# A change to a kernel

A Trainium2 kernel in raw Bass. Each change is traced through the code before it is run; then its result is given, and at the end why.

## The inputs

From the reference program:

~~~python
kernel_name = 'mk_adj_preln_d2_adj_r2_84d26c'
_drawn_inputs = setup_inputs
def setup_inputs(seed: int=0):
    np.random.seed(seed)
    _w = jnp.asarray
    def _rec_inputs():
        import jax
        import jax.numpy as jnp
        _gk = jax.random.key(seed)
        x = -0.0005207 + 1.001 * jax.random.normal(jax.random.fold_in(_gk, 1), (4096, 128), jnp.float32)
        _a = jax.random.bernoulli(jax.random.fold_in(_gk, 2), 0.00195312, (4096, 4096))
        _a = jnp.logical_or(_a, jnp.swapaxes(_a, -1, -2))
        _a = jnp.logical_or(_a, jnp.eye(4096, dtype=bool))
        adj = _a.astype(jnp.int32)
        return (x, adj)
    x, adj = _rec_inputs()
    def _L0_gnn_setup():
        import math
        import jax, jax.numpy as jnp
        import numpy as np
        N = 4096
        F_IN = 128
        F_OUT = 128
        key = jax.random.key(seed)
        ks = jax.random.split(key, 9)
        s = 1.0 / math.sqrt(F_IN)
        return {'x': jax.random.normal(ks[0], (N, F_IN), dtype=jnp.float32), 'adj': jax.random.randint(ks[1], (N, N), 0, 2, dtype=jnp.int32), 'Wq': jax.random.uniform(ks[2], (F_OUT, F_IN), jnp.float32, -s, s), 'bq': jax.random.uniform(ks[3], (F_OUT,), jnp.float32, -s, s), 'Wk': jax.random.uniform(ks[4], (F_OUT, F_IN), jnp.float32, -s, s), 'bk': jax.random.uniform(ks[5], (F_OUT,), jnp.float32, -s, s), 'Wv': jax.random.uniform(ks[6], (F_OUT, F_IN), jnp.float32, -s, s), 'bv': jax.random.uniform(ks[7], (F_OUT,), jnp.float32, -s, s)}
    _L0_gnn_all = _L0_gnn_setup()
    _L0_gnn_in = {k: v for k, v in _L0_gnn_all.items() if k in ('Wq', 'bq', 'Wk', 'bk', 'Wv', 'bv')}
    del _L0_gnn_all
    def _L1_gnn_setup():
        import jax, jax.numpy as jnp
        import numpy as np
        NEG_INF = -9000000000000000.0
        key = jax.random.key(seed)
        k1, k2, k3, k4 = jax.random.split(key, 4)
        N, F = (4096, 128)
        node = jax.random.normal(k1, (N, F), dtype=jnp.float32)
        adj = jax.random.randint(k2, (N, N), 0, 2, dtype=jnp.int32)
        W = jax.random.normal(k3, (F, F), dtype=jnp.float32) * (1.0 / np.sqrt(F))
        a = jax.random.normal(k4, (2 * F, 1), dtype=jnp.float32) * (1.0 / np.sqrt(F))
        return {'node': node, 'adj': adj, 'W': W, 'a': a}
    _L1_gnn_all = _L1_gnn_setup()
    _L1_gnn_in = {k: v for k, v in _L1_gnn_all.items() if k in ('W', 'a')}
    del _L1_gnn_all
    return {'x': x, 'adj': adj, 'L0_gnn_Wq': _L0_gnn_in['Wq'], 'L0_gnn_bq': _L0_gnn_in['bq'], 'L0_gnn_Wk': _L0_gnn_in['Wk'], 'L0_gnn_bk': _L0_gnn_in['bk'], 'L0_gnn_Wv': _L0_gnn_in['Wv'], 'L0_gnn_bv': _L0_gnn_in['bv'], 'L1_gnn_W': _L1_gnn_in['W'], 'L1_gnn_a': _L1_gnn_in['a']}
def setup_inputs(seed=0):
    import zlib
    import numpy as np
    out = dict(_drawn_inputs(seed))
    spreads = {}
    factors = {'L0_gnn_Wq': 5.81, 'L0_gnn_bq': 8.0, 'L0_gnn_Wk': 5.347, 'L0_gnn_bk': 8.0}
    for name, (base, spread) in spreads.items():
        noise = np.random.default_rng([zlib.crc32(name.encode()), seed]).standard_normal(out[name].shape)
        drawn = base * np.exp(spread * noise) if base else spread * noise
        out[name] = jnp.asarray(drawn.astype(out[name].dtype))
    for name, factor in factors.items():
        out[name] = (out[name] * factor).astype(out[name].dtype)
    return out
~~~

## The kernel

This version passes the check below. Parts that the changes do not touch are left out, as marked.

~~~python
from contextlib import ExitStack
import concourse.bass as bass
from concourse import mybir
DT = mybir.dt
F32, F32R, BF16, FP8, I32, U32, U16, U8 = DT.float32, DT.float32r, DT.bfloat16, DT.float8e4, DT.int32, DT.uint32, DT.uint16, DT.uint8
ALU = mybir.AluOpType
ACT = mybir.ActivationFunctionType
AX = mybir.AxisListType
N = 4096
D = 128
T = N // D
NC = T // 4
PART = 1024
NP = N // PART
NEG = -9000000000000000.0
LEAK = 0.01
EPS = 1e-5
LOWEST = -3.4028235e38
# ... lines 19 to 21 left out
class Steps:
    def __init__(self, eng, sem, base=0):
        self.eng, self.sem, self.base, self.n = eng, sem, base, 0
# ... lines 25 to 27 left out
    def wait(self):
        self.eng.wait_ge(self.sem, self.base + self.n)
# ... lines 30 to 32 left out
def wait(eng, sem, value):
    if not isinstance(value, int) or value > 0:
        eng.wait_ge(sem, value)
def low_half(words):
    return words.bitcast(BF16)[:, 0::2]
def high_half(words):
    return words.bitcast(BF16)[:, 1::2]
def norm_and_project(nc, tag, ident, eps, x_sb, stats, xc, hT, hooks, jobs, job_sems, x_in=None):
    def sem(name):
        return ctx.enter_context(nc.semaphore(f"{tag}_{name}"))
# ... lines 43 to 45 left out
    with ExitStack() as ctx:
# ... lines 47 to 56 left out
        bn, moments, root, rstd, shift = (stats[k] for k in ("bn", "moments", "root", "rstd", "shift"))
# ... lines 58 to 64 left out
        def _(act):
# ... lines 66 to 74 left out
            def normalise(c):
                act.wait_ge(inverse_ready, c + 1)
                for t in range(4 * c, 4 * c + 4):
                    last = nc.scalar.activation(xc[:, t, :], x_sb[:, t, :], ACT.Identity, bias=shift[:, t:t + 1],
                                                scale=rstd[:, t:t + 1])
                last.then_inc(h_ready, 1)
# ... lines 81 to 102 left out
        def _(dve):
            steps = Steps(dve, own)
            hook("vector", dve, steps)
            def moments_of(c):
                dve.wait_ge(x_in[c], 16)
                for t in range(4 * c, 4 * c + 4):
                    last = nc.vector.bn_stats(bn[:, t, :], x_sb[:, t, :])
                steps.do(last)
                for t in range(4 * c, 4 * c + 4):
                    last = nc.vector.bn_aggr(moments[:, t, :], bn[:, t, :])
                last.then_inc(var_ready, 1)
            def all_moments():
# ... lines 115 to 121 left out
                nc.vector.scalar_tensor_tensor(out=var, in0=var, scalar=1.0 / D, in1=root[:],
                                               op0=ALU.mult, op1=ALU.add).then_inc(var_ready, 1)
            def inverse(c):
# ... lines 125 to 127 left out
                if x_in:
                    nc.vector.scalar_tensor_tensor(out=shift[:, cs], in0=moments[:, cs, 0], scalar=-1.0, in1=rstd[:, cs],
                                                   op0=ALU.mult, op1=ALU.mult).then_inc(inverse_ready, 1)
            def normalise(c):
                for t in range(4 * c, 4 * c + 4):
                    last = nc.vector.tensor_scalar(xc[:, t, :], x_sb[:, t, :], moments[:, t, 0:1], rstd[:, t:t + 1],
                                                   ALU.subtract, ALU.mult)
                last.then_inc(h_ready, 1)
# ... lines 136 to 184 left out
def build(nc, x, adj, wq, bq, wk, bk, wv, bv, w1, a1, out):
# ... lines 186 to 189 left out
    with ExitStack() as whole:
        def sb(ctx, name, shape, dt):
            return ctx.enter_context(nc.sbuf_tensor(name, shape, dt))
        def pb(ctx, name, shape, dt=F32):
            return ctx.enter_context(nc.psum_tensor(name, shape, dt))
        def sem(name):
            return whole.enter_context(nc.semaphore(name))
        ident = sb(whole, "ident", [D, D], F32)
        ones = sb(whole, "ones", [D, D], F32)
        eps = sb(whole, "eps", [D, 1], F32)
        w_next = sb(whole, "w_next", [D, D], F32)
        wa = sb(whole, "wa", [D, 2], F32)
        wa_rep = sb(whole, "wa_rep", [D, D], F32)
        bv_rep = sb(whole, "bv_rep", [D, D], F32)
        x_sb = sb(whole, "x_sb", [D, T, D], F32)
        stats = dict(bn=sb(whole, "bn", [D, T, 6], F32), moments=sb(whole, "moments", [D, T, 2], F32),
                     root=sb(whole, "root", [D, T], F32), rstd=sb(whole, "rstd", [D, T], F32), shift=sb(whole, "shift", [D, T], F32))
        row_max = sb(whole, "row_max", [D, 4, NP], F32)
        neg_max = sb(whole, "neg_max", [D, 4], F32)
        row_sum = sb(whole, "row_sum", [D, 4, NP], F32)
        pool_gate = sb(whole, "pool_gate", [D, 5], F32)
        table_gate = sb(whole, "table_gate", [D, 3], F32)
        gate = sb(whole, "gate", [D, 4 * NP + 1], F32)
        inv_sum = sb(whole, "inv_sum", [D, 2], F32)
        const_ready, loaded, x_in = sem("const_ready"), sem("weights_loaded"), [sem(f"x_in{c}") for c in range(NC)]
        turn_done, turn_read = sem("weight_turned"), sem("turned_copied")
        extras_done, vectors_in = sem("extras_done"), sem("vectors_loaded")
        adj_in = [sem("adj_in_even"), sem("adj_in_odd")]
        words_in = [sem("words_in_even"), sem("words_in_odd")]
        def use_table(n, function):
            nc.scalar.activation(table_gate[:, n:n + 1], eps[:], function)
# ... lines 221 to 228 stand in the diff
                xc = sb(c1, "xc", [D, T, D], F32)
                hT = sb(c1, "hT", [D, N], F32)
                raw = [sb(c1, f"raw_w{i}", [D, D], F32) for i in range(3)] + [w_next]
                turned = [sb(c1, f"turned_w{i}", [D, D], F32) for i in range(4)]
                a_cols = sb(c1, "a_cols", [D, 2], F32)
                bias = sb(c1, "bias", [D, 3], F32)
                bv_row = sb(c1, "bv_row", [1, D], F32)
                pw = pb(c1, "pw", [D, 512])
                def load_x(sp):
                    for c in range(NC):
                        sp.dma_start(x_sb[:, 4 * c:4 * c + 4, :].rearrange("p (g k) f -> p g k f", k=2), x_tiles[c]).then_inc(x_in[c], 16)
                    sp.wait_ge(loaded, 16 * len(weights))
                    for b in range(2):
                        sp.dma_start(adj_sb[b][:], adj_tiles[0, b // 2, b % 2]).then_inc(adj_in[b], 16)
                def constants(pool):
                    pool.memset(eps[:], EPS).then_inc(const_ready, 1)
                    pool.memset(ident[:], 0.0).then_inc(const_ready, 1)
                    pool.wait_ge(const_ready, 2)
                    pool.affine_select(out=ident[:], in_=ident[:], compare_op=ALU.not_equal, fill=1.0, base=0,
                                       pattern=[[-1, D]], channel_multiplier=1).then_inc(const_ready, 1)
                    pool.memset(ones[:], 1.0).then_inc(const_ready, 1)
                    for dst, src in vectors:
                        pool.dma_start(dst, src).then_inc(vectors_in, 16)
# ... lines 252 to 254 left out
                           (bv_row[:], bv.rearrange("(o f) -> o f", o=1)),
                           (a_cols[:, 0:1], a1[0:D, :]), (a_cols[:, 1:2], a1[D:2 * D, :])]
                def load_weights(act):
                    act.wait_ge(const_ready, 1)
                    use_table(0, ACT.Sqrt)
                    for dst, src in weights:
                        act.dma_start(dst, src).then_inc(loaded, 16)
# ... lines 262 to 267 stand in the diff
                        nc.vector.tensor_copy(turned[i][:], pw[:, D * i:D * i + D]).then_inc(turn_read, 1)
                def constants_in(pe):
                    pe.wait_ge(const_ready, 4)
                def turn_weights(pe):
                    pe.wait_ge(loaded, 16 * len(weights))
                    for i in range(4):
                        last = nc.tensor.transpose(pw[:, D * i:D * i + D], raw[i][:], ident[:])
# ... lines 275 to 280 left out
                def copy_extras(dve, steps):
                    dve.wait_ge(extras_done, 1)
                    steps.do(nc.vector.tensor_copy(wa[:], pw[:, 0:2]))
                    nc.vector.tensor_copy(bv_rep[:], pw[:, D:2 * D])
                    nc.vector.tensor_scalar(wa_rep[:], ident[:], 0.0, wa[:, 0:1], ALU.mult, ALU.add)
                def cols(c):
                    return slice(512 * c, 512 * c + 512)
                def by_tile(ps):
# ... lines 289 to 299 stand in the diff
                    return nc.scalar.activation(k_hi[:, cols(c)], ps[:], ACT.Identity, bias=bias[:, 1:2])
                def k_low(ps, c):
                    return nc.vector.scalar_tensor_tensor(out=k_lo[:, cols(c)], in0=ps[:], scalar=bias[:, 1:2],
                                                          in1=k_hi[:, cols(c)].bitcast(F32), op0=ALU.add, op1=ALU.subtract)
                def v_product(ps, c):
                    for b in range(4):
# ... lines 306 to 308 left out
                def v_high(ps, c):
                    return nc.scalar.activation(v_parts[:, 4 * c:4 * c + 4, 0, :], by_tile(ps), ACT.Copy)
                def v_low(ps, c):
                    return nc.vector.tensor_tensor(v_parts[:, 4 * c:4 * c + 4, 1, :], by_tile(ps),
                                                   v_parts[:, 4 * c:4 * c + 4, 0, :], ALU.subtract)
                norm_and_project(nc, "first", ident, eps, x_sb, stats, xc, hT,
# ... lines 315 to 329 stand in the diff
            STEPS = 3
# ... lines 331 to 357 stand in the diff
                        wait(sp, bytes_ready, 4 * c + b - 1)
                        sp.dma_start(adj_sb[b % 2][:], adj_tiles[c, b // 2, b % 2]).then_inc(adj_in[b % 2], 16)
# ... lines 360 to 399 stand in the diff
                        steps.do(nc.gpsimd.tensor_tensor(att_exp[:], att_exp[:], ones[:], ALU.subtract))
# ... lines 401 to 441 stand in the diff
                        nc.scalar.activation(att_neg[:], att[:], ACT.Relu, scale=-1.0).then_inc(att_cut, 1)
                        nc.scalar.activation(att_pos[:], att[:], ACT.Relu)
                        act.wait_ge(att_cut, s + 1)
                        nc.scalar.activation(att_exp[:], att_neg[:], ACT.Exp, scale=-1.0).then_inc(att_exp_ready, 1)
                    copy_q(0, 0)
# ... lines 447 to 509 stand in the diff
                    def moments_of(s):
                        last = s if isinstance(s, int) else bass.ds(s, 1)
                        xs, bn = x_sb[:, last], stats["bn"][:, last]
# ... lines 513 to 555 stand in the diff
                            col = slice(PART * k + 512 * h, PART * k + 512 * h + 512)
                            o = ps_s[k % 2][:, 512 * h:512 * h + 512]
                            nc.tensor.matmul(o, q[:, 0, :], k_hi[:, col], start=True, stop=False)
# ... lines 559 to 613 stand in the diff
            neg_s2 = sb(second, "neg_s2", [D, T], F32)
            s1_row = sb(second, "s1_row", [D, N], F32)
            v1 = [sb(second, f"v1_{i}", [D, T, D + 1], F32) for i in range(2)]
            h_sum = sb(second, "h_sum", [D, D], F32)
            top = sb(second, "top", [D, 2], F32)
            top_turned = sb(second, "top_turned", [2, 1], F32)
# ... lines 620 to 625 left out
            def sign_bytes(par, src, t):
                return nc.scalar.activation(by_key_tile(lower[par], t), src.rearrange("p (s i) -> p s i", s=4), ACT.Sign,
                                            bias=s_col[:, t, 1:2], saturate=False)
# ... lines 629 to 631 left out
            def load_mask(sp, g, b, par):
                dst = upper[par][:, PART * b:PART * b + PART].bitcast(BF16).rearrange("w (c i) -> w c i", i=D)
                sp.dma_start(dst, mask_dram[g, b], transpose=True).then_inc(words_in[par], 16)
# ... lines 635 to 637 left out
            def cut_lower(par, b):
                up, low = (m[par][:, PART * b:PART * b + PART] for m in (upper, lower))
                return nc.vector.scalar_tensor_tensor(out=low, in0=low, scalar=4, in1=up, op0=ALU.logical_shift_right,
                                                      op1=ALU.bitwise_and)
            def cut_upper(par, b):
                up, low = (m[par][:, PART * b:PART * b + PART] for m in (upper, lower))
                return nc.vector.tensor_tensor(up, up, low, ALU.bitwise_xor)
            signs_ready, scaled_ready, lower_ready, parts_ready = (
                sem("signs_ready"), sem("mask_scaled"), sem("lower_part_ready"), sem("mask_cut"))
            with ExitStack() as c3:
# ... lines 648 to 652 left out
                high_out, product_read = sem("second_high_out"), sem("second_product_read")
                top_ready, top_t, top_d, top_b = sem("top_ready"), sem("top_turned"), sem("top_diag_ready"), sem("top_spread")
                def first_masks(sp):
# ... lines 656 to 658 left out
                    for g in range(2):
                        sp.wait_ge(words_in[g], 64)
# ... lines 661 to 672 left out
                def weigh(ps, c):
                    nc.vector.tensor_scalar(neg_s2[:, 4 * c:4 * c + 4], s_col[:, 4 * c:4 * c + 4, 1], -1.0, None, ALU.mult)
                    for i in range(2):
                        w = v1[i][:, 4 * c:4 * c + 4, D]
                        last = nc.vector.scalar_tensor_tensor(out=v1[i][:, 4 * c:4 * c + 4, 0:D], in0=chunk(h_sb, c), scalar=0.0,
# ... lines 678 to 707 left out
                def find_top(dve, steps):
# ... lines 709 to 715 left out
                    nc.vector.tensor_scalar(hT_diag[:], ident[:], hT_total[:], None, ALU.mult).then_inc(top_ready, 1)
# ... lines 717 to 724 left out
                    nc.vector.tensor_scalar(top_diag[:], ident[0:2, 0:2], top_turned[:], None, ALU.mult).then_inc(top_d, 1)
# ... lines 726 to 741 left out
            prep_exp, ac_ready = sem("prep_exponents"), sem("ac_ready")
            row_copied, strip_done = sem("row_copied"), sem("strip_summed")
# ... lines 744 to 750 left out
            with ExitStack() as c4:
# ... lines 752 to 764 left out
                ps_t = [pb(c4, f"g_ps_t{i}", [D, 512]) for i in range(2)]
                ps_a = pb(c4, "g_ps_acc", [D, 2, D])
                s2_row = s1_row
                acc_g = sums[0][:, 0].rearrange("p f k -> p (f k)")[:, 0:2 * D].rearrange("p (k f) -> p k f", k=2)
                scores = big[0][:].bitcast(F32)
# ... lines 770 to 791 left out
                def _(sp):
                    def fast(sp):
                        def store(g, b):
                            sp.wait_ge(epi2, 4 * g + b + 1)
                            sp.dma_start(out_tiles[g, b // 2, b % 2], res[b % 2][:]).then_inc(stored[b % 2], 16)
# ... lines 797 to 825 left out
                def _(dve):
# ... lines 827 to 886 left out
                    def general(dve):
# ... lines 888 to 902 left out
                        def strip(s):
                            steps = Steps(dve, g_own, G_STEPS * s)
                            dve.wait_ge(g_adj, 16 * s + 16)
                            src = adj_g.rearrange("p (g w k) -> p g k w", w=D, k=2)
# ... lines 907 to 915 left out
                            for k in range(NP):
                                part = slice(PART * k, PART * k + PART)
# ... lines 918 to 937 left out
                def _(act):
                    def fast(act):
# ... lines 940 to 950 left out
                        def body(g, par, more=True):
                            if more:
                                act.wait_ge(signs_ready, g + 1)
                                src = (slice(512 * (g + 1), 512 * (g + 2)) if isinstance(g, int) else bass.ds(g * 512 + 512, 512))
# ... lines 955 to 972 left out
                    def general(act):
                        nc.scalar.activation(h_parts[:, :, 0, :], h_sb[:], ACT.Relu).then_inc(g_high, 1)
                        def strip(s):
                            act.wait_ge(g_max, s + 1)
                            nc.scalar.activation(scores, scores, ACT.Exp, bias=neg_max[:, 0:1],
                                                 accum_out=row_sum[:, 0, 0:1]).then_inc(g_exp, 1)
# ... lines 979 to 990 left out
                def _(pe):
# ... lines 992 to 1006 left out
                    def general(pe):
# ... lines 1008 to 1011 left out
                        def strip(s):
                            pe.wait_ge(g_split, s + 1)
                            wait(pe, g_acc, s)
                            for j in range(NC + 1):
                                if j < NC:
                                    wait(pe, g_pT, 8 * s + j - 1)
                                    for i in range(4):
                                        col = 512 * j + D * i
# ... lines 1020 to 1048 left out
~~~

## The check

Each version is built for the chip and then run in the instruction-level simulator with its race detector on. The run must end, and the outputs must be finite and agree with the reference within bounds. A version can fail by a data race, a semaphore race, a deadlock, NaN or inf, wrong values, a read of memory that it has not written, or a refusal by the build. The simulator fills memory that was never written with NaN and refuses most reads of bytes that still belong to an earlier tile.

## Change 1, to the kernel above

~~~diff
--- before.py
+++ after.py
@@ -221,8 +221,8 @@
         with ExitStack() as first:
             k_hi = sb(first, "k_hi", [D, N], F32R)
             k_lo = sb(first, "k_lo", [D, N], F32R)
-            q_hi = sb(first, "q_hi", [D, N], F32)
-            q_lo = sb(first, "q_lo", [D, N], F32)
+            q_sb = sb(first, "q_sb", [D, N], F32)
+            ident_half = sb(first, "ident_half", [D, D], BF16)
             v_parts = sb(first, "v_parts", [D, T, 2, D], BF16)
             adj_sb = [sb(first, f"adj_sb{i}", [D, N], I32) for i in range(2)]
             with ExitStack() as c1:
@@ -262,6 +262,7 @@
                 def copy_turned(dve, steps):
                     dve.wait_ge(vectors_in, 16 * len(vectors))
                     nc.vector.tensor_scalar(bias[:, 2:3], bias[:, 0:1], float(D) ** -0.5, None, ALU.mult)
+                    nc.vector.tensor_copy(ident_half[:], ident[:])
                     dve.wait_ge(turn_done, 1)
                     nc.vector.tensor_scalar(turned[0][:], pw[:, 0:D], float(D) ** -0.5, None, ALU.mult).then_inc(turn_read, 1)
                     for i in range(1, 4):
@@ -289,11 +290,8 @@
                     return ps[:].rearrange("p (t f) -> p t f", f=D)
                 def q_product(ps, c):
                     return nc.tensor.matmul(ps[:], turned[0][:], hT[:, cols(c)], start=True, stop=True)
-                def q_high(ps, c):
-                    return nc.scalar.activation(q_hi[:, cols(c)].bitcast(F32R), ps[:], ACT.Identity, bias=bias[:, 2:3])
-                def q_low(ps, c):
-                    return nc.vector.scalar_tensor_tensor(out=q_lo[:, cols(c)], in0=ps[:], scalar=bias[:, 2:3],
-                                                          in1=q_hi[:, cols(c)], op0=ALU.add, op1=ALU.subtract)
+                def q_copy(ps, c):
+                    return nc.vector.tensor_scalar(q_sb[:, cols(c)], ps[:], bias[:, 2:3], None, ALU.add)
                 def k_product(ps, c):
                     return nc.tensor.matmul(ps[:], turned[1][:], hT[:, cols(c)], start=True, stop=True)
                 def k_high(ps, c):
@@ -315,15 +313,17 @@
                                  dict(sync=load_x, gpsimd=constants, scalar=load_weights, vector_early=copy_turned,
                                       tensor=constants_in, tensor_early=turn_weights, tensor_end=extras,
                                       vector_end=copy_extras),
-                                 [(q_product, q_high, q_low), (k_product, k_high, k_low), (v_product, v_high, v_low)],
+                                 [(k_product, k_high, k_low), (v_product, v_high, v_low), (q_product, None, q_copy)],
                                  (sem("first_high_out"), sem("first_product_read")), x_in)
             mask_ready = sem("mask_ready")
-            q_ready, s_ready, masked = sem("q_strip_ready"), sem("scores_ready"), sem("scores_masked")
-            max_ready, exp_done, low_ready = sem("max_ready"), sem("exp_done"), sem("pT_low_ready")
-            t_done, pT_ready, pv_done = sem("p_transposed"), sem("pT_ready"), sem("pv_done")
+            q_ready, q_low_ready = sem("q_strip_ready"), sem("q_low_ready")
+            s_ready, masked = sem("scores_ready"), sem("scores_masked")
+            max_ready, exp_done, low_done = sem("max_ready"), sem("exp_done"), sem("low_parts_made")
+            t_done, hiT_ready, pv_done = sem("high_parts_turned"), sem("hiT_ready"), sem("pv_done")
+            lowT_in = [sem(f"low_parts_turned{k}") for k in range(NP)]
             acc_out, att_ready, att_exp_ready, epi_done = (
                 sem("acc_out"), sem("att_ready"), sem("att_exp_ready"), sem("epilogue_done"))
-            att_cut = sem("att_cut")
+            att_cut, turn_gate = sem("att_cut"), sem("low_turn_gate")
             own, pool_own = sem("vector_steps"), sem("pool_steps")
             gate_ready = sem("pool_gate_ready")
             bytes_ready, m_stored = sem("mask_bytes_ready"), [sem("even_masks_stored"), sem("odd_masks_stored")]
@@ -331,27 +331,36 @@
             with ExitStack() as c2:
                 mask = [sb(c2, f"mask_neg{i}", [D, N], BF16) for i in range(2)]
                 scores = [sb(c2, f"scores{i}", [D, N], F32) for i in range(2)]
-                pT_high = [sb(c2, f"pT_high{i}", [D, 512], BF16) for i in range(4)]
-                pT_low = [sb(c2, f"pT_low{i}", [D, 512], BF16) for i in range(4)]
+                hiT = [sb(c2, f"hiT{i}", [D, PART], BF16) for i in range(NP)]
+                low = sb(c2, "low", [D, N], BF16)
+                lowT = sb(c2, "lowT", [D, T, D], BF16)
                 q_strip = [sb(c2, f"q_strip{i}", [D, 2, D], F32R) for i in range(2)]
                 acc_sb = sb(c2, "acc_sb", [D, 2, D], F32)
                 att = sb(c2, "att", [D, D], F32)
                 att_pos = sb(c2, "att_pos", [D, D], F32)
                 att_neg = sb(c2, "att_neg", [D, D], F32)
                 att_exp = sb(c2, "att_exp", [D, D], F32)
+                mask_bytes = [sb(c2, f"mask_bytes{i}", [D, N], U8) for i in range(2)]
                 ps_s = [pb(c2, f"ps_s{i}", [D, PART]) for i in range(2)]
-                ps_t = [pb(c2, f"ps_t{i}", [D, 512]) for i in range(3)]
-                ps_a = pb(c2, "ps_acc", [D, 2, D])
-                mask_bytes = [sb(c2, f"mask_bytes{i}", [D, N], U8) for i in range(2)]
+                ps_t = [pb(c2, f"ps_t{i}", [D, PART], BF16) for i in range(2)]
+                ps_a = [pb(c2, f"ps_acc{i}", [D, 512]) for i in range(2)]
                 block = c2.enter_context(nc.Block())
+                def part(k):
+                    return slice(PART * k, PART * k + PART)
+                def has(c, b, off):
+                    return not isinstance(c, int) or 0 <= 4 * c + b + off < T
+                def at(c, b, off):
+                    return (c + (b + off) // 4, (b + off) % 4)
+                def strip_cols(n):
+                    return bass.ds(n * D, D) if not isinstance(n, int) else slice(n * D, n * D + D)
                 def all_periods(eng, period):
                     for b in range(4):
-                        period(0, b, 2)
+                        period(0, b)
                     with eng.Fori(1, NC - 1) as c:
                         for b in range(4):
-                            period(c, b, 2)
+                            period(c, b)
                     for b in range(4):
-                        period(NC - 1, b, min(3 - b, 2))
+                        period(NC - 1, b)
                 @block.sync
                 def _(sp):
                     def load(c, b):
@@ -360,40 +369,68 @@
                     def store(c, b):
                         sp.wait_ge(bytes_ready, 4 * c + b + 1)
                         sp.dma_start(mask_dram[c, b], mask_bytes[b % 2][:].bitcast(BF16)).then_inc(m_stored[b % 2], 16)
+                    def turn_low(c, b, k):
+                        s = 4 * c + b
+                        sp.wait_ge(low_done, 4 * s + k + 1)
+                        sp.sem_inc(turn_gate, 1)
+                        if not (isinstance(s, int) and s == 0):
+                            sp.wait_ge(pv_done, 8 * s + 2 * k - 6)
+                            sp.sem_inc(turn_gate, 1)
+                        sp.dma_start(lowT[:, 8 * k:8 * k + 8, :], low[:, part(k)], transpose=True).then_inc(lowT_in[k], 16)
                     load(0, 2)
                     store(0, 0)
                     load(0, 3)
                     store(0, 1)
-                    with sp.Fori(1, NC) as c:
-                        for b in range(4):
-                            load(c, b)
-                            store(c - 1 if b < 2 else c, (b + 2) % 4)
-                    store(NC - 1, 2)
-                    store(NC - 1, 3)
+                    turn_low(0, 0, 0)
+                    turn_low(0, 0, 1)
+                    def period(c, b):
+                        turn_low(c, b, 2)
+                        turn_low(c, b, 3)
+                        if has(c, b, 4):
+                            load(*at(c, b, 4))
+                        if has(c, b, 2):
+                            store(*at(c, b, 2))
+                        if has(c, b, 1):
+                            turn_low(*at(c, b, 1), 0)
+                            turn_low(*at(c, b, 1), 1)
+                    all_periods(sp, period)
                     for b in range(2):
                         sp.wait_ge(m_stored[b], 16 * T // 2)
                 @block.gpsimd
                 def _(pool):
                     nc.gpsimd.memset(pool_gate[:, 0:1], 0.0).then_inc(gate_ready, 1)
                     pool.wait_ge(gate_ready, 1)
+                    def pass_gate(b):
+                        nc.gpsimd.tensor_tensor(pool_gate[:, 1 + b:2 + b], pool_gate[:, 0:1], pool_gate[:, 0:1], ALU.add)
                     def make_bytes(c, b):
                         s = 4 * c + b
                         pool.wait_ge(adj_in[b % 2], 32 * c + 16 * (b // 2 + 1))
-                        if not (isinstance(c, int) and s < 2):
+                        if not (isinstance(s, int) and s < 2):
                             pool.wait_ge(m_stored[b % 2], 16 * (s // 2) if isinstance(s, int) else 32 * c + 16 * (b // 2))
                         if not isinstance(s, int):
-                            nc.gpsimd.tensor_tensor(pool_gate[:, 1 + b:2 + b], pool_gate[:, 0:1], pool_gate[:, 0:1], ALU.add)
-                        nc.gpsimd.tensor_scalar(mask_bytes[b % 2][:], adj_sb[b % 2][:], 1.0, 0.0, ALU.min, ALU.max).then_inc(bytes_ready, 1)
+                            pass_gate(b)
+                        for k in range(NP):
+                            last = nc.gpsimd.tensor_scalar(mask_bytes[b % 2][:, part(k)], adj_sb[b % 2][:, part(k)], 1.0, 0.0,
+                                                           ALU.min, ALU.max)
+                        last.then_inc(bytes_ready, 1)
                     def make_mask(c, b):
                         s = 4 * c + b
                         pool.wait_ge(bytes_ready, s + 1)
-                        if not (isinstance(c, int) and s < 2):
+                        if not (isinstance(s, int) and s < 2):
                             pool.wait_ge(masked, 4 * (s - 2) + 4)
                         if not isinstance(s, int):
-                            nc.gpsimd.tensor_tensor(pool_gate[:, 1 + b:2 + b], pool_gate[:, 0:1], pool_gate[:, 0:1], ALU.add)
-                        out = mask[b % 2][:].rearrange("p (g k w) -> p g k w", w=D, k=2)
-                        src = mask_bytes[b % 2][:].rearrange("p (g w k) -> p g k w", w=D, k=2)
-                        nc.gpsimd.tensor_scalar(out, src, -NEG, NEG, ALU.mult, ALU.add).then_inc(mask_ready, 1)
+                            pass_gate(b)
+                        for k in range(NP):
+                            out = mask[b % 2][:, part(k)].rearrange("p (g k w) -> p g k w", w=D, k=2)
+                            src = mask_bytes[b % 2][:, part(k)].rearrange("p (g w k) -> p g k w", w=D, k=2)
+                            nc.gpsimd.tensor_scalar(out, src, -NEG, NEG, ALU.mult, ALU.add).then_inc(mask_ready, 1)
+                    def q_low(c, b):
+                        s = 4 * c + b
+                        pool.wait_ge(q_ready, s + 1)
+                        if not isinstance(s, int):
+                            pass_gate(b)
+                        nc.gpsimd.tensor_tensor(q_strip[b % 2][:, 1, :], q_sb[:, strip_cols(s)],
+                                                q_strip[b % 2][:, 0, :].bitcast(F32), ALU.subtract).then_inc(q_low_ready, 1)
                     def add_elu(s):
                         steps = Steps(pool, pool_own, 2 * s)
                         pool.wait_ge(att_exp_ready, s + 1)
@@ -401,41 +438,44 @@
                         steps.do(nc.gpsimd.tensor_tensor(att_exp[:], att_exp[:], att_pos[:], ALU.add))
                         xs = x_sb[:, s, :] if isinstance(s, int) else x_sb[:, bass.ds(s, 1), :].rearrange("p o f -> p (o f)")
                         nc.gpsimd.tensor_tensor(xs, xs, att_exp[:], ALU.add).then_inc(epi_done, 1)
+                    q_low(0, 0)
+                    q_low(0, 1)
                     for b in range(3):
                         make_bytes(0, b)
                         if b < 2:
                             make_mask(0, b)
-                    def period(c, b, ahead):
-                        last = isinstance(c, int) and c == NC - 1
-                        if not (isinstance(c, int) and 4 * c + b < 2):
-                            add_elu(4 * c + b - 2)
-                        if not (last and b > 1):
-                            make_mask(c + (b + 2) // 4, (b + 2) % 4)
-                        if not (last and b > 0):
-                            make_bytes(c + (b + 3) // 4, (b + 3) % 4)
+                    def period(c, b):
+                        if has(c, b, 2):
+                            make_mask(*at(c, b, 2))
+                            q_low(*at(c, b, 2))
+                        if has(c, b, -3):
+                            add_elu(4 * c + b - 3)
+                        if has(c, b, 3):
+                            make_bytes(*at(c, b, 3))
                     all_periods(pool, period)
-                    add_elu(T - 2)
-                    add_elu(T - 1)
+                    for s in range(T - 3, T):
+                        add_elu(s)
                 @block.scalar
                 def _(act):
-                    def copy_q(t, par):
-                        src = bass.ds(t * D, D) if not isinstance(t, int) else slice(t * D, t * D + D)
-                        nc.scalar.activation(q_strip[par][:, 0, :], q_hi[:, src], ACT.Copy).then_inc(q_ready, 1)
-                        nc.scalar.activation(q_strip[par][:, 1, :], q_lo[:, src], ACT.Copy).then_inc(q_ready, 1)
+                    def copy_q(n, par):
+                        if not (isinstance(n, int) and n < 2):
+                            act.wait_ge(s_ready, 4 * (n - 2) + 4)
+                        nc.scalar.activation(q_strip[par][:, 0, :], q_sb[:, strip_cols(n)], ACT.Copy).then_inc(q_ready, 1)
                     def exps(n, bn, k):
                         if k == 0:
                             act.wait_ge(max_ready, n + 1)
-                        sc = scores[bn % 2][:, PART * k:PART * k + PART]
+                        sc = scores[bn % 2][:, part(k)]
                         nc.scalar.activation(sc, sc, ACT.Exp, bias=neg_max[:, bn:bn + 1],
                                              accum_out=row_sum[:, bn, k:k + 1]).then_inc(exp_done, 1)
-                    def copy_pT(s, j):
-                        act.wait_ge(t_done, 8 * s + j + 1)
-                        wait(act, pv_done, 8 * s + j - 3)
-                        nc.scalar.activation(pT_high[j % 4][:], ps_t[j % 3][:], ACT.Copy).then_inc(pT_ready, 1)
-                    def acc_copy(s):
+                    def copy_hiT(s, k):
+                        act.wait_ge(t_done, 4 * s + k + 1)
+                        wait(act, pv_done, 8 * s + 2 * k - 6)
+                        nc.scalar.activation(hiT[k][:], ps_t[k % 2][:], ACT.Copy).then_inc(hiT_ready, 1)
+                    def acc_copy(s, b):
                         act.wait_ge(pv_done, 8 * s + 8)
                         wait(act, att_ready, s)
-                        nc.scalar.activation(acc_sb[:], ps_a[:], ACT.Copy).then_inc(acc_out, 1)
+                        nc.scalar.activation(acc_sb[:].rearrange("p k f -> p (k f)"), ps_a[b % 2][:, 0:2 * D],
+                                             ACT.Copy).then_inc(acc_out, 1)
                     def elu_exp(s):
                         act.wait_ge(att_ready, s + 1)
                         wait(act, epi_done, s)
@@ -447,63 +487,56 @@
                     copy_q(1, 1)
                     for k in range(NP):
                         exps(0, 0, k)
-                    def period(c, b, ahead):
+                    def period(c, b):
                         s, bn = 4 * c + b, (b + 1) % 4
-                        first = isinstance(c, int) and c == 0 and b == 0
-                        copy_pT(s, 0)
-                        if not first:
-                            acc_copy(s - 1)
-                        if ahead == 2:
-                            act.wait_ge(s_ready, 4 * s + 4)
+                        ahead = has(c, b, 1)
+                        copy_hiT(s, 0)
+                        if has(c, b, 2):
                             copy_q(s + 2, b % 2)
-                        copy_pT(s, 1)
-                        copy_pT(s, 2)
-                        copy_pT(s, 3)
+                        copy_hiT(s, 1)
+                        copy_hiT(s, 2)
                         if ahead:
                             exps(s + 1, bn, 0)
                             exps(s + 1, bn, 1)
-                        copy_pT(s, 4)
-                        copy_pT(s, 5)
+                        if has(c, b, -1):
+                            acc_copy(s - 1, b + 1)
+                        copy_hiT(s, 3)
                         if ahead:
                             exps(s + 1, bn, 2)
-                        copy_pT(s, 6)
-                        if ahead:
                             exps(s + 1, bn, 3)
-                        copy_pT(s, 7)
-                        if not first:
-                            elu_exp(s - 1)
+                        if has(c, b, -2):
+                            elu_exp(s - 2)
                     all_periods(act, period)
-                    acc_copy(T - 1)
+                    elu_exp(T - 2)
+                    acc_copy(T - 1, 3)
                     elu_exp(T - 1)
                     use_table(1, ACT.Sqrt)
                 @block.vector
                 def _(dve):
-                    def add_mask(n, bn, ks):
-                        if ks[0] == 0:
-                            dve.wait_ge(mask_ready, n + 1)
-                        for k in ks:
-                            wait(dve, t_done, 8 * (n - 2) + 2 * k + 2)
-                            dve.wait_ge(s_ready, 4 * n + k + 1)
-                            nc.vector.memset(gate[:, NP * bn + k:NP * bn + k + 1], 0.0)
-                            part = slice(PART * k, PART * k + PART)
-                            nc.vector.tensor_tensor_reduce(
-                                out=scores[bn % 2][:, part], in0=ps_s[k % 2][:], in1=mask[bn % 2][:, part], scale=1.0,
-                                scalar=LOWEST, op0=ALU.add, op1=ALU.max, accum_out=row_max[:, bn, k:k + 1]).then_inc(masked, 1)
+                    def add_mask(n, bn, k):
+                        dve.wait_ge(mask_ready, 4 * n + k + 1)
+                        wait(dve, t_done, 4 * (n - 2) + k + 1)
+                        dve.wait_ge(s_ready, 4 * n + k + 1)
+                        nc.vector.memset(gate[:, NP * bn + k:NP * bn + k + 1], 0.0)
+                        nc.vector.tensor_tensor_reduce(
+                            out=scores[bn % 2][:, part(k)], in0=ps_s[k % 2][:], in1=mask[bn % 2][:, part(k)], scale=1.0,
+                            scalar=LOWEST, op0=ALU.add, op1=ALU.max, accum_out=row_max[:, bn, k:k + 1]).then_inc(masked, 1)
                     def find_max(n, bn):
                         dve.wait_ge(masked, 4 * n + 4)
                         nc.vector.tensor_reduce(out=neg_max[:, bn:bn + 1], in_=row_max[:, bn, :], axis=AX.X,
                                                 op=ALU.max, negate=True).then_inc(max_ready, 1)
-                    def low_part(s, j):
-                        dve.wait_ge(pT_ready, 8 * s + j + 1)
-                        nc.vector.tensor_tensor(pT_low[j % 4][:], ps_t[j % 3][:], pT_high[j % 4][:],
-                                                ALU.subtract).then_inc(low_ready, 1)
+                    def low_part(s, b, k):
+                        dve.wait_ge(exp_done, 4 * s + k + 1)
+                        wait(dve, lowT_in[k], 16 * s)
+                        p = scores[b % 2][:, part(k)]
+                        nc.vector.tensor_tensor(low[:, part(k)], p, high_half(p), ALU.subtract).then_inc(low_done, 1)
                     def normalise(s, b):
                         steps = Steps(dve, own, STEPS * s)
                         steps.do(nc.vector.tensor_reduce(out=inv_sum[:, 0:1], in_=row_sum[:, b, :], axis=AX.X, op=ALU.add))
                         steps.do(nc.vector.reciprocal(inv_sum[:, 1:2], inv_sum[:, 0:1]))
                         dve.wait_ge(acc_out, s + 1)
                         wait(dve, att_exp_ready, s)
-                        wait(dve, epi_done, s)
+                        wait(dve, epi_done, s - 1)
                         steps.do(nc.vector.tensor_tensor(acc_sb[:, 0, :], acc_sb[:, 0, :], acc_sb[:, 1, :], ALU.add))
                         nc.vector.scalar_tensor_tensor(out=att[:], in0=acc_sb[:, 0, :], scalar=inv_sum[:, 1:2], in1=bv_rep[:],
                                                        op0=ALU.mult, op1=ALU.add).then_inc(att_ready, 1)
@@ -513,43 +546,46 @@
                         if not isinstance(s, int):
                             xs, bn = (m.rearrange("p o f -> p (o f)") for m in (xs, bn))
                         nc.vector.bn_stats(bn, xs)
-                    add_mask(0, 0, (0, 1, 2, 3))
+                    for k in range(NP):
+                        add_mask(0, 0, k)
                     find_max(0, 0)
-                    add_mask(1, 1, (0, 1))
-                    def period(c, b, ahead):
+                    add_mask(1, 1, 0)
+                    low_part(0, 0, 0)
+                    low_part(0, 0, 1)
+                    add_mask(1, 1, 1)
+                    def period(c, b):
                         s, bn = 4 * c + b, (b + 1) % 4
-                        first = isinstance(c, int) and c == 0 and b == 0
-                        low_part(s, 0)
+                        ahead = has(c, b, 1)
+                        low_part(s, b, 2)
                         if ahead:
-                            add_mask(s + 1, bn, (2,))
-                        low_part(s, 1)
+                            add_mask(s + 1, bn, 2)
+                        low_part(s, b, 3)
                         if ahead:
-                            add_mask(s + 1, bn, (3,))
+                            add_mask(s + 1, bn, 3)
                             find_max(s + 1, bn)
-                        low_part(s, 2)
-                        low_part(s, 3)
-                        if not first:
-                            normalise(s - 1, (b + 3) % 4)
-                        if ahead == 2:
-                            add_mask(s + 2, (b + 2) % 4, (0,))
-                        low_part(s, 4)
-                        low_part(s, 5)
-                        low_part(s, 6)
-                        if ahead == 2:
-                            add_mask(s + 2, (b + 2) % 4, (1,))
-                        low_part(s, 7)
-                        if not first and not (isinstance(c, int) and s < 2):
-                            moments_of(s - 2)
+                        if has(c, b, -2):
+                            normalise(s - 2, (b + 2) % 4)
+                        if has(c, b, 2):
+                            add_mask(s + 2, (b + 2) % 4, 0)
+                        if ahead:
+                            low_part(s + 1, bn, 0)
+                            low_part(s + 1, bn, 1)
+                        if has(c, b, 2):
+                            add_mask(s + 2, (b + 2) % 4, 1)
+                        if has(c, b, -4):
+                            moments_of(s - 4)
                     all_periods(dve, period)
+                    normalise(T - 2, 2)
+                    moments_of(T - 4)
                     normalise(T - 1, 3)
-                    moments_of(T - 2)
-                    dve.wait_ge(epi_done, T)
-                    moments_of(T - 1)
+                    for s in range(T - 3, T):
+                        dve.wait_ge(epi_done, s + 1)
+                        moments_of(s)
                 @block.tensor
                 def _(pe):
                     def make_scores(n, bn, k):
                         if k == 0:
-                            pe.wait_ge(q_ready, 2 * n + 2)
+                            pe.wait_ge(q_low_ready, n + 1)
                         wait(pe, masked, 4 * n + k - 1)
                         q = q_strip[bn % 2]
                         for h in range(2):
@@ -559,55 +595,62 @@
                             nc.tensor.matmul(o, q[:, 0, :], k_lo[:, col], start=False, stop=False)
                             last = nc.tensor.matmul(o, q[:, 1, :], k_hi[:, col], start=False, stop=True)
                         last.then_inc(s_ready, 1)
-                    def transpose(s, b, j):
+                    def turn_high(s, b, k):
+                        pe.wait_ge(exp_done, 4 * s + k + 1)
+                        wait(pe, hiT_ready, 4 * s + k - 1)
+                        high = high_half(scores[b % 2][:, part(k)])
+                        for i in range(8):
+                            block_of = slice(D * i, D * i + D)
+                            last = nc.tensor.transpose(ps_t[k % 2][:, block_of], high[:, block_of], ident_half[:])
+                        last.then_inc(t_done, 1)
+                    def times_v(s, b, j):
                         if j % 2 == 0:
-                            pe.wait_ge(exp_done, 4 * s + j // 2 + 1)
-                        wait(pe, low_ready, 8 * s + (j - 2 if j >= 3 else (-1, 0, -2)[j]))
+                            pe.wait_ge(hiT_ready, 4 * s + j // 2 + 1)
+                            pe.wait_ge(lowT_in[j // 2], 16 * s + 16)
+                        if j == 0:
+                            wait(pe, acc_out, s - 1)
+                        acc = ps_a[b % 2]
                         for i in range(4):
-                            col = 512 * j + D * i
-                            last = nc.tensor.transpose(ps_t[j % 3][:, D * i:D * i + D], scores[b % 2][:, col:col + D], ident[:])
-                        last.then_inc(t_done, 1)
-                    def times_v(s, j):
-                        pe.wait_ge(low_ready, 8 * s + j + 1)
-                        if j == 0:
-                            wait(pe, acc_out, s)
-                        for i in range(4):
-                            part = slice(D * i, D * i + D)
                             t = 4 * j + i
-                            nc.tensor.matmul(ps_a[:], pT_high[j % 4][:, part], v_parts[:, t, :, :], start=(t == 0), stop=False)
-                            last = nc.tensor.matmul(ps_a[:, 0, :], pT_low[j % 4][:, part], v_parts[:, t, 0, :], start=False,
+                            high = hiT[j // 2][:, D * (t % 8):D * (t % 8) + D]
+                            nc.tensor.matmul(acc[:, 0:2 * D], high, v_parts[:, t, :, :], start=(t == 0), stop=False)
+                            last = nc.tensor.matmul(acc[:, 0:D], lowT[:, t, :], v_parts[:, t, 0, :], start=False,
                                                     stop=(t == T - 1))
                         last.then_inc(pv_done, 1)
                     for k in range(NP):
                         make_scores(0, 0, k)
                     make_scores(1, 1, 0)
                     make_scores(1, 1, 1)
-                    def period(c, b, ahead):
+                    def period(c, b):
                         s, bn = 4 * c + b, (b + 1) % 4
-                        transpose(s, b, 0)
+                        before, ahead, ahead2 = has(c, b, -1), has(c, b, 1), has(c, b, 2)
+                        turn_high(s, b, 0)
+                        if before:
+                            times_v(s - 1, b + 1, 4)
                         if ahead:
                             make_scores(s + 1, bn, 2)
-                        transpose(s, b, 1)
+                        turn_high(s, b, 1)
+                        if before:
+                            times_v(s - 1, b + 1, 5)
                         if ahead:
                             make_scores(s + 1, bn, 3)
-                        transpose(s, b, 2)
-                        times_v(s, 0)
-                        transpose(s, b, 3)
-                        times_v(s, 1)
-                        if ahead == 2:
+                        if before:
+                            times_v(s - 1, b + 1, 6)
+                        turn_high(s, b, 2)
+                        if before:
+                            times_v(s - 1, b + 1, 7)
+                        if ahead2:
                             make_scores(s + 2, (b + 2) % 4, 0)
-                        transpose(s, b, 4)
-                        times_v(s, 2)
-                        transpose(s, b, 5)
-                        times_v(s, 3)
-                        transpose(s, b, 6)
-                        times_v(s, 4)
-                        if ahead == 2:
+                        times_v(s, b, 0)
+                        turn_high(s, b, 3)
+                        times_v(s, b, 1)
+                        if ahead2:
                             make_scores(s + 2, (b + 2) % 4, 1)
-                        transpose(s, b, 7)
-                        for j in range(5, NC):
-                            times_v(s, j)
+                        times_v(s, b, 2)
+                        times_v(s, b, 3)
                     all_periods(pe, period)
+                    for j in range(4, NC):
+                        times_v(T - 1, 3, j)
         with ExitStack() as second:
             h_sb = sb(second, "h_sb", [D, T, D], F32)
             s_col = sb(second, "s_col", [D, T, 2], F32)
~~~

### Trace

1. Hunks, in order.
- `q_hi`/`q_lo` become `q_sb` (16 KiB) and `ident_half` (256 B).
- `copy_turned` gains a copy of `ident` to bf16.
- `q_high`/`q_low` become `q_copy`; the q job moves last with `None` as its high stage.
- Semaphores: `q_low_ready`, `low_done`, `hiT_ready`, four `lowT_in`, `turn_gate`.
- c2 buffers: `hiT`, `low`, `lowT`; `ps_t` is two bf16 tiles and `ps_a` two banks.
- SP gets DMA transposes, Pool gets `q_low` and part-wise masks, and ACT, DVE and PE are rescheduled.

2. Space. `first` holds 16+16+16+0.25+16+32 = 96.25 KiB. c2 holds mask 16, scores 32, hiT 8, low 8, lowT 8, q_strip 2, acc_sb 1, four att buffers 2, bytes 8 = 85 KiB. The whole-kernel buffers add about 20.5 KiB. The total is near 202 KiB, against about 208 usable. PSUM: `ps_s` 2×2 banks, `ps_t` 1024×2 B = one bank each, `ps_a` one bank each: 8 banks exactly.

3. Does `ident_half` read a finished `ident`? The copy follows `vectors_in`, but stands before `turn_done`. The vector DMAs are issued by Pool after `affine_select`, whose increment brings `const_ready` to 3; nothing printed makes Pool wait for that value before the DMAs. Issue order alone is a weak link. Whether DVE has already consumed a PE product (PE waits `const_ready` 4 in `constants_in`) when the `vector_early` hook runs is in left-out lines. This stays an open risk, not a proven fault.

4. `(q_product, None, q_copy)`: the handling of `None` is left out. `q_copy` reads one PSUM tensor with a pointer scalar and writes fp32 to SBUF, which is legal.

5. Loop bounds. NC = 8, T = 32, Fori covers c = 1..6. `has` returns true for symbolic c: the lowest s is 4, so offset -4 gives 0; the highest is 27, so offset 4 gives 31. Both are in range. Literal ends c = 0 and 7 are filtered by the test.

6. q strips. `copy_q(n)` waits `s_ready` 4(n-2)+4, so PE has read strip n-2, and PE had waited `q_low_ready` n-1, so Pool's read is over too. `q_low(n)` waits `q_ready` n+1 and inherits that order before writing half 1. PE waits `q_low_ready` n+1. With one increment per strip, n=0 waits 1 and n=31 waits 32.

7. Masks. `make_mask` now increments four times; `add_mask` waits 4n+k+1. Slot reuse waits `masked` 4(s-2)+4. A 1024-byte part contains four whole groups of 256, so the permutation is unchanged. `make_bytes` increments once on its last part, keeping the load and store counts valid.

8. `low` and `lowT`. `low_part(s,k)` waits `exp_done` 4s+k+1 and `lowT_in[k]` 16s, so the previous DMA has read that part. SP waits `low_done` 4s+k+1. DVE issues parts 0,1 of strip s+1 after parts 2,3 of s, so counts run in order. The DMA overwrites tiles 8k..8k+7 last read by `times_v(s-1,2k+1)`, which is `pv_done` 8(s-1)+2k+2 = 8s+2k-6, the exact wait. For s=0 it is skipped and nothing is stored there. `times_v` waits 16s+16. Only one DMA per `lowT_in[k]` is in flight, so partial increments cannot meet another wait. `turn_gate` is only incremented, never waited upon.

9. DMA form: 2-byte elements, 128 partitions, SBUF destination, issued from SP. The Trainium skill's page on DMA bandwidth and descriptors allows this and warns of corruption between two transposing streams; these all come from SP. Output `[128,8,128]` from `[128,1024]` matches the shape style of `load_mask`.

10. High half. `high_half` truncates an fp32, and the remainder is put in bf16, leaving about 2^-16 relative error. Transposes have bf16 input and output; each 128-column block is even and word aligned. ACT reads bf16 from PSUM, which is legal. `turn_high` waits `hiT_ready` 4s+k-1, so the copy two parts back has released that bank. `hiT[k]` reuse waits 8s+2k-6, right as in step 8. The matmul output is now flat 256 columns against a `[2,128]` moving view; element counts agree, and the Trainium skill does not say more.

11. Accumulators. `times_v(s,·,0)` waits `acc_out` s-1, meaning strip s-2, the last owner of `ps_a[b%2]`, has been copied. Index `b + 1` for strip s-1 has the right parity. The group starts once at t=0; the narrower matmuls add into columns already written, and no other group starts in that bank.

12. Scores. `add_mask(n,k)` waits `t_done` 4(n-2)+k+1, closing PE reads. DVE's own `low_part(n-2,k)` comes earlier, parts 0,1 in period n-3, parts 2,3 in period n-2, and `find_max(n-1)` waits `masked` 4n behind them, before the writes of n. `ps_s` reuse still waits `masked` 4n+k-1.

13. Does a cycle exist, middle period s? ACT `copy_hiT(s,2)` needs `pv_done` 8s-2, PE's `times_v(s-1,5)`, issued before `turn_high(s,2)`. `find_max(s+1)` needs `make_scores(s+1,3)`, also before that. `exps(s+1,0)` then proceeds. `acc_copy(s-1)` needs `times_v(s-1,7)` and `att_ready` s-1, from `normalise(s-2)`, which uses `acc_out` s-1 and `att_exp_ready` s-2 from period s-1. SP `turn_low(s,3)` needs `pv_done` 8s, reached without itself, since `times_v(s-1,6)` needs the previous strip's DMA. SP's `turn_low(s+1,1)` needs 8s+4, which uses only parts 0,1 of s. No cycle.

14. First and last. Prelude `make_scores(1,1,1)` needs `masked` 4; `add_mask(1,1,1)` follows `low_part(0,0,1)`, needing only `exp_done` 2. At the tail, ACT runs `elu_exp(30)`, `acc_copy(31)`, `elu_exp(31)`; DVE's `normalise(30)` needs `acc_out` 31 from period 31, and `normalise(31)` needs `att_exp_ready` 31. These alternate cleanly.

15. The weakened `epi_done` wait. `moments_of(s-4)` needs `epi_done` s-3; `normalise(s-2)` waits exactly s-3 just before. After the loop `normalise(30)` waits 29 for `moments_of(28)`, and 29..31 have explicit waits. `att` overwrite is covered by `att_exp_ready` s, and `att_exp`/`att_pos` reuse by ACT's `epi_done` wait. `row_sum` reuse is ordered through `max_ready` after the stepped read.

16. Weighing: the riskiest new printed access is the DMA write to `lowT`, closed by `sp.wait_ge(pv_done, 8 * s + 2 * k - 6)`. The remaining doubts are a possible race on `ident` in `copy_turned`, and the unseen treatment of `None`. No printed line yields a certain fault, so a pass is forecast.

Verdict before the run: it passes the check (chance of passing: 71 in 100).

### Result

The version failed with a data race.

~~~text
RaceCondition: Single-core race (core 0)
READ(ident) without proper synchronization with prior op WRITE(ident) which is Pool instruction #8, but this READ is only synchronized with Pool instructions through #6.
Prior Instruction I-68 :  PL TensorScalarAffineSelect out=[dt.float32@ident_set:[[128, 128], [1, 128]]] in=[R[Pool_val_1065353216_69], dt.float32@ident_set:[[128, 128], [1, 128]]] base=0 pattern=[[-1, 128]] channel_multiplier=1 compare_op=AluOpType.not_equal fill_value=nan  update:S[const_ready]++1
Current Instruction I-231 : DVE TensorCopy out=[dt.bfloat16@ident_half_set:[[128, 128], [1, 128]]] in=[dt.float32@ident_set:[[128, 128], [1, 128]]] 
~~~

## Trying a fix

Step 3 found this race: the DVE read of `ident` into `ident_half` (I-231) is ordered with Pool only through #6, while `affine_select` is #8 (I-68). The copy needs its own wait on `const_ready`; the count 4 covers every Pool constant, as in `constants_in`.

~~~diff
--- before.py
+++ after.py
@@ -263,4 +263,5 @@
                     dve.wait_ge(vectors_in, 16 * len(vectors))
                     nc.vector.tensor_scalar(bias[:, 2:3], bias[:, 0:1], float(D) ** -0.5, None, ALU.mult)
+                    dve.wait_ge(const_ready, 4)
                     nc.vector.tensor_copy(ident_half[:], ident[:])
                     dve.wait_ge(turn_done, 1)
~~~

The four printed Pool increments make `const_ready` 4 reachable, and none follows that could race with the new wait. Pool waits for no DVE result in `constants`, so no cycle arises, and no space is added. `ident_half` is next read in the later block. The early race may have hidden a fault in the strip schedule or in the left-out treatment of `None`; steps 6 to 15 hold on recount, so a pass is likelier. Chance of passing: 77 in 100.

The patched version failed with a data race.

~~~text
RaceCondition: Single-core race (core 0)
WRITE(pool_gate) without proper synchronization with prior op WRITE(pool_gate) which is Pool instruction #78, but this WRITE is only synchronized with Pool instructions through #77.
Prior Instruction I-1044 :  PL TensorTensor wait:S[scores_masked]>=R[Pool_tmp_1041] out=[dt.float32@pool_gate_set+3:[[5, 128], [1, 1]]] in=[dt.float32@pool_gate_set:[[5, 128], [1, 1]], dt.float32@pool_gate_set:[[5, 128], [1, 1]]] op=AluOpType.add 
Current Instruction I-1050 :  PL TensorTensor wait:S[q_strip_ready]>=R[Pool_tmp_1036] out=[dt.float32@pool_gate_set+3:[[5, 128], [1, 1]]] in=[dt.float32@pool_gate_set:[[5, 128], [1, 1]], dt.float32@pool_gate_set:[[5, 128], [1, 1]]] op=AluOpType.add 
~~~

### A second try, on top of the first

The first fault is gone; another that it hid now shows. In the symbolic loop `make_mask` and `q_low` of one strip run back to back, and both call `pass_gate(b)` with the same `b`. For `b` = 2 both write column 3 of `pool_gate`, the `+3` in the message. The write in `make_mask` (I-1044, #78) carries the `scores_masked` wait; the one in `q_low` (I-1050) carries the `q_strip_ready` wait, which does not cover #78. The order through #77 likely comes from `bytes_ready`, on which `make_mask` has just waited. The new call in `q_low` set this off. Its gate needs columns of its own: four more, reused only after four strips. The gates of `make_bytes` and `make_mask` stay ordered through `bytes_ready`, so they may share.

~~~diff
--- before.py
+++ after.py
@@ -208,5 +208,5 @@
         neg_max = sb(whole, "neg_max", [D, 4], F32)
         row_sum = sb(whole, "row_sum", [D, 4, NP], F32)
-        pool_gate = sb(whole, "pool_gate", [D, 5], F32)
+        pool_gate = sb(whole, "pool_gate", [D, 9], F32)
         table_gate = sb(whole, "table_gate", [D, 3], F32)
         gate = sb(whole, "gate", [D, 4 * NP + 1], F32)
@@ -430,5 +430,5 @@
                         pool.wait_ge(q_ready, s + 1)
                         if not isinstance(s, int):
-                            pass_gate(b)
+                            pass_gate(4 + b)
                         nc.gpsimd.tensor_tensor(q_strip[b % 2][:, 1, :], q_sb[:, strip_cols(s)],
                                                 q_strip[b % 2][:, 0, :].bitcast(F32), ALU.subtract).then_inc(q_low_ready, 1)
~~~

`q_low` now writes columns 5 to 8, apart from columns 1 to 4. Before strip s+4 reuses one, `q_ready` s+5 implies `s_ready` for strip s+2, whose scores waited for `q_low_ready` s+3, after the gate of strip s. The cost is 16 bytes per partition, within the margin of step 2. No semaphore count changes. Later symbolic periods and the tail have not yet been exercised, so another hidden race is the main risk. Chance of passing: 72 in 100.

The patched version passed the check.

The pass confirms the wait on `const_ready` together with the four further columns of `pool_gate`; the patched version was not run on a chip. The columns were not tested without the wait. The wait cures the first fault, and the change stays whole. The further columns remove the reported overlap of the second, but the writes to the shared column would have left the same value, so that part of the patch only quiets the check. The count 4 also covers the `ones` memset, which the read of `ident` does not need; by the printed increments 3 would do for `ident`.

## Why change 1 failed

The deciding rule, from the first message and the Trainium skill's GPSIMD page, is that the issue of a later Pool instruction is no completion signal for an earlier one. `vectors_in` shows that Pool issued the vector DMAs, not that the select before them completed. Before the change, the printed DVE read of `ident` in `copy_extras` stood after `extras_done`, behind PE's `pe.wait_ge(const_ready, 4)`.

Whether stale bytes ever appear on a chip is not run.

The second message applies the same rule within Pool: queue order does not order two writes of one gate column for the race detector. Before the change, only `make_bytes` and `make_mask` used these columns, with the wait on `bytes_ready` between them. Both clashing writes store the same sum of column 0 with itself, so this clash would leave the same value in either order.

The trace in hindsight. Step 3 reached the exact pair and wrote "nothing printed makes Pool wait for that value before the DMAs", then filed it as "an open risk, not a proven fault". It left to unprinted lines whether some earlier PE product already orders DVE. In the printed part of `copy_turned`, the wait that carries PE's order, `dve.wait_ge(turn_done, 1)`, stands after the copy.

The race detector needs a missing order, not an unlucky schedule, so "possible race" in step 16 should have weighed more against the pass.

Steps 6 and 7 follow the strips and masks but not the gate writes. Listing each caller of `pass_gate` with its column would have shown `make_mask` and `q_low` writing one column in turn. Those lines are all printed, so the sentence in step 16, "No printed line yields a certain fault", was false. The recount in the first try passed over the gates as well.

To carry over. When a change adds a read of a Pool-built constant ahead of an existing wait, check that the reader is ordered after the builder's completion, by its own wait or through another engine that waited for it. The completion of a DMA issued later by Pool does not stand in for it, unless Pool waited for the builder, or drained, before issuing that DMA. When a helper that writes scratch gains a caller, check what orders its writes against those of the earlier callers.
